# Spectral-normalised self-attention over eight image batches with scaled residual

A Trainium2 kernel in raw Bass, and a series of changes to it. Each change is traced through the code, then its result is given.

The kernel loads weights and both layouts of x, then finds the spectral norms through small matmuls, a square root and a reciprocal chain that ends in `inv_sigma`. It projects two chunks of four batches to g and f, splits each value into a high and a low part for the F32R matmuls, and forms values with the product of the h and c weights. For each of eight batches the tensor engine computes scores for the row maxima and transposed scores with the maxima subtracted, the scalar engine takes the exponential, and the tensor engine multiplies by values carrying an extra column of ones that yields the row sums. The vector engine divides by those sums, Pool or the vector engine adds x and the folded bias, and sync stores the result. Semaphores alone order the five engines, and PSUM banks are reused in turn under counts such as `max_ready`, `probs_ready` and `scaled`.

## The reference

~~~python
import numpy as np
import jax
import jax.numpy as jnp
def _softmax(x, axis=-1):
    return jax.nn.softmax(x, axis=axis)
def _gelu(x):
    return jax.nn.gelu(x, approximate=True)
def _silu(x):
    return jax.nn.silu(x)
def _sigmoid(x):
    return jax.nn.sigmoid(x)
def _layernorm(x, axis=-1, eps=1e-05):
    m = jnp.mean(x, axis=axis, keepdims=True)
    v = jnp.var(x, axis=axis, keepdims=True)
    return (x - m) / jnp.sqrt(v + eps)
def _scatter_add(tgt, idx, src, axis=0):
    return tgt.at[idx].add(src)
def _segment_sum(src, seg, n):
    return jax.ops.segment_sum(src, seg, n)
kernel_name = 'mk_conv_seq_d1_conv_nhwc256_r4_55cb96'
def setup_inputs(seed: int=0):
    np.random.seed(seed)
    _w = jnp.asarray
    def _rec_inputs():
        import jax
        import jax.numpy as jnp
        _gk = jax.random.key(seed)
        x = 7.22e-05 + 1 * jax.random.normal(jax.random.fold_in(_gk, 1), (8, 16, 16, 64), jnp.float32)
        return x
    x = _rec_inputs()
    def _L0_conv_setup():
        import jax, jax.numpy as jnp
        import numpy as np
        def _l2n(v, eps=1e-12):
            return v / (jnp.linalg.norm(v) + eps)
        def _sn(W, u):
            v = _l2n(W.T @ u)
            u_new = _l2n(W @ v)
            v = jax.lax.stop_gradient(v)
            u_new = jax.lax.stop_gradient(u_new)
            sigma = u_new @ (W @ v)
            return W / sigma
        def _conv1x1(x, W, b, u):
            return jnp.einsum('bhwc,cd->bhwd', x, _sn(W, u)) + b
        key = jax.random.key(seed)
        ks = jax.random.split(key, 14)
        B, H, W, C = (8, 16, 16, 64)
        Cq = C // 8
        s = lambda fan_in: 1.0 / np.sqrt(fan_in)
        return {'x': jax.random.normal(ks[0], (B, H, W, C), jnp.float32), 'Wf': jax.random.normal(ks[1], (C, Cq), jnp.float32) * s(C), 'bf': jnp.zeros((Cq,), jnp.float32), 'uf': jax.random.normal(ks[2], (C,), jnp.float32), 'Wg': jax.random.normal(ks[3], (C, Cq), jnp.float32) * s(C), 'bg': jnp.zeros((Cq,), jnp.float32), 'ug': jax.random.normal(ks[4], (C,), jnp.float32), 'Wh': jax.random.normal(ks[5], (C, C), jnp.float32) * s(C), 'bh': jnp.zeros((C,), jnp.float32), 'uh': jax.random.normal(ks[6], (C,), jnp.float32), 'Wc': jax.random.normal(ks[7], (C, C), jnp.float32) * s(C), 'bc': jnp.zeros((C,), jnp.float32), 'uc': jax.random.normal(ks[8], (C,), jnp.float32), 'gamma': jnp.float32(0.7)}
    _L0_conv_all = _L0_conv_setup()
    _L0_conv_in = {k: v for k, v in _L0_conv_all.items() if k in ('Wf', 'bf', 'uf', 'Wg', 'bg', 'ug', 'Wh', 'bh', 'uh', 'Wc', 'bc', 'uc', 'gamma')}
    del _L0_conv_all
    return {'x': x, 'L0_conv_Wf': _L0_conv_in['Wf'], 'L0_conv_bf': _L0_conv_in['bf'], 'L0_conv_uf': _L0_conv_in['uf'], 'L0_conv_Wg': _L0_conv_in['Wg'], 'L0_conv_bg': _L0_conv_in['bg'], 'L0_conv_ug': _L0_conv_in['ug'], 'L0_conv_Wh': _L0_conv_in['Wh'], 'L0_conv_bh': _L0_conv_in['bh'], 'L0_conv_uh': _L0_conv_in['uh'], 'L0_conv_Wc': _L0_conv_in['Wc'], 'L0_conv_bc': _L0_conv_in['bc'], 'L0_conv_uc': _L0_conv_in['uc'], 'L0_conv_gamma': _L0_conv_in['gamma']}
def reference(x, L0_conv_Wf, L0_conv_bf, L0_conv_uf, L0_conv_Wg, L0_conv_bg, L0_conv_ug, L0_conv_Wh, L0_conv_bh, L0_conv_uh, L0_conv_Wc, L0_conv_bc, L0_conv_uc, L0_conv_gamma):
    import jax
    import jax.numpy as jnp
    def _L0_conv_ref(x, Wf, bf, uf, Wg, bg, ug, Wh, bh, uh, Wc, bc, uc, gamma):
        import jax, jax.numpy as jnp
        import numpy as np
        def _l2n(v, eps=1e-12):
            return v / (jnp.linalg.norm(v) + eps)
        def _sn(W, u):
            v = _l2n(W.T @ u)
            u_new = _l2n(W @ v)
            v = jax.lax.stop_gradient(v)
            u_new = jax.lax.stop_gradient(u_new)
            sigma = u_new @ (W @ v)
            return W / sigma
        def _conv1x1(x, W, b, u):
            return jnp.einsum('bhwc,cd->bhwd', x, _sn(W, u)) + b
        B, H, W, C = x.shape
        N = H * W
        flat = lambda t: t.reshape(B, N, t.shape[-1])
        f = flat(_conv1x1(x, Wf, bf, uf))
        g = flat(_conv1x1(x, Wg, bg, ug))
        h = flat(_conv1x1(x, Wh, bh, uh))
        s = jnp.einsum('bqd,bkd->bqk', g, f)
        beta = jax.nn.softmax(s, axis=-1)
        o = jnp.einsum('bqk,bkc->bqc', beta, h)
        o = o.reshape(B, H, W, C)
        o = _conv1x1(o, Wc, bc, uc)
        return gamma * o + x
    def _gn(v, G=32, eps=1e-05):
        B_, H_, W_, C_ = v.shape
        g = v.reshape(B_, H_, W_, G, C_ // G)
        m = jnp.mean(g, axis=(1, 2, 4), keepdims=True)
        s = jnp.var(g, axis=(1, 2, 4), keepdims=True)
        return ((g - m) / jnp.sqrt(s + eps)).reshape(v.shape)
    def _ln_c(v, eps=1e-06):
        m = jnp.mean(v, axis=-1, keepdims=True)
        s = jnp.var(v, axis=-1, keepdims=True)
        return (v - m) / jnp.sqrt(s + eps)
    def _ln_t(v, eps=1e-05):
        m = jnp.mean(v, axis=-1, keepdims=True)
        s = jnp.var(v, axis=-1, keepdims=True)
        return (v - m) / jnp.sqrt(s + eps)
    def _to_tokens(v):
        B_, H_, W_, C_ = v.shape
        return v.reshape(B_, H_ * W_, C_)
    def _from_tokens(t, like):
        return t.reshape(like.shape)
    x = _L0_conv_ref(x, L0_conv_Wf, L0_conv_bf, L0_conv_uf, L0_conv_Wg, L0_conv_bg, L0_conv_ug, L0_conv_Wh, L0_conv_bh, L0_conv_uh, L0_conv_Wc, L0_conv_bc, L0_conv_uc, L0_conv_gamma)
    return x
_drawn_inputs = setup_inputs
def setup_inputs(seed=0):
    import zlib
    import numpy as np
    out = dict(_drawn_inputs(seed))
    spreads = {'L0_conv_bf': (0.0, 0.8),
     'L0_conv_bg': (0.0, 0.369),
     'L0_conv_bh': (0.0, 0.1),
     'L0_conv_bc': (0.0, 0.1)}
    factors = {'L0_conv_uh': 3.383, 'L0_conv_uc': 3.322}
    for name, (base, spread) in spreads.items():
        noise = np.random.default_rng([zlib.crc32(name.encode()), seed]).standard_normal(out[name].shape)
        drawn = base * np.exp(spread * noise) if base else spread * noise
        out[name] = jnp.asarray(drawn.astype(out[name].dtype))
    for name, factor in factors.items():
        out[name] = (out[name] * factor).astype(out[name].dtype)
    return out
~~~

## The kernel

This version passes the check below.

~~~python
from contextlib import ExitStack
import numpy as np
import concourse.bass as bass
from concourse import mybir
P = 128
B, N, C, D = 8, 256, 64, 8
CHUNKS = 2
SETS = B // CHUNKS
PAIRS = SETS // 2
J = N // P
ROWS = P // SETS
BLOCKS = ROWS // D
V1 = C + 1
EPS = 1e-12
F32 = mybir.dt.float32
F32R = mybir.dt.float32r
ALU = mybir.AluOpType
ACT = mybir.ActivationFunctionType
AX_X = mybir.AxisListType.X
COLS = {}
_at = 0
for _name, _n in (("w_fg", D), ("w_hc", C), ("u_fg", 1), ("u_hc", 1), ("norm_rhs", 8), ("half", 2), ("b_h", 1),
                  ("w_g", 2 * ROWS), ("w_f", 2 * ROWS), ("bias_g", 1), ("bias_f", 1), ("neg_level_g", 1),
                  ("neg_level_f", 1), ("gamma", 1), ("w_hT", P), ("b_c", C)):
    COLS[_name] = (_at, _at + _n)
    _at += _n
NCONST = _at
NORM_CONST = COLS["w_g"][0]
def attention(nc, xt, x, consts, out):
    x_tok = x.rearrange("(s c) (p j) f -> c p s (j f)", c=CHUNKS, j=J)
    out_tok = out.rearrange("(s c) (p j) f -> c p s (j f)", c=CHUNKS, j=J)
    with ExitStack() as ctx:
        def sb(name, shape, dt=F32):
            return ctx.enter_context(nc.sbuf_tensor(name, shape, dt))
        def bank(name):
            return ctx.enter_context(nc.psum_tensor(name, [P, 512], F32))
        def sem(name):
            return ctx.enter_context(nc.semaphore(name))
        cst = sb("cst", [P, NCONST])
        x_t = sb("x_t", [P, CHUNKS, PAIRS, N])
        x_sb = sb("x_sb", [P, CHUNKS, SETS, J, C])
        y = sb("y", [P, 2])
        junk = sb("junk", [P, D + C])
        twice_norm = sb("twice_norm", [P, 2, 4])
        root = sb("root", [P, 8])
        recip_root = sb("recip_root", [P, 8])
        newton = sb("newton", [P, 8])
        r_y = sb("r_y", [P, 2, 2])
        r_w = sb("r_w", [P, 2, 2])
        r_w1 = sb("r_w1", [P, 2, 2])
        inv_sigma = sb("inv_sigma", [P, 2, 2])
        inv_hc = sb("inv_hc", [P, 1])
        v_scale = sb("v_scale", [P, 1])
        bh_wc_row = sb("bh_wc_row", [P, C])
        bias_row = sb("bias_row", [P, C])
        bias_out = sb("bias_out", [P, C])
        w_v = sb("w_v", [P, 2, C])
        gf = sb("gf", [P, CHUNKS, 2, N])
        gf_hi = sb("gf_hi", [P, CHUNKS, 2, N], F32R)
        g_op = sb("g_op", [P, CHUNKS, N], F32R)
        f_lv = sb("f_lv", [P, CHUNKS, N], F32R)
        ident = sb("ident", [P, P])
        neg_ones = sb("neg_ones", [P, P], F32R)
        v_sb = sb("v_sb", [P, CHUNKS, PAIRS, J, 2, V1])
        row_max = sb("row_max", [P, B, J])
        max_diag = sb("max_diag", [P, 2, J, P], F32R)
        p_t = sb("p_t", [P, 3, J, N])
        r_sum = sb("r_sum", [P, B, J])
        o_sb = sb("o_sb", [P, B, J, C])
        one = nc.const_aps.tensor(1.0, [P, 1], mybir.dt.bfloat16)
        table_out = sb("table_out", [P, 2])
        ps_norm = bank("ps_norm")
        ps_gf = [bank("ps_gf0"), bank("ps_gf1")]
        ps_s = [bank("ps_s0"), bank("ps_s1")]
        ps_st = [bank("ps_st0"), bank("ps_st1")]
        ps_v = bank("ps_v")
        def const(name, lo=0, hi=P):
            a, b = COLS[name]
            return cst[lo:hi, a:b]
        norm_consts_in = sem("norm_consts_in")
        consts_in = sem("consts_in")
        xt_in = [sem("xt_in0"), sem("xt_in1")]
        x_in = [sem("x_in0"), sem("x_in1")]
        zeros_set = sem("zeros_set")
        ident_zero = sem("ident_zero")
        ident_set = sem("ident_set")
        ones_set = sem("ones_set")
        t_ready = sem("t_ready")
        y_ready = sem("y_ready")
        norm_rhs_ready = sem("norm_rhs_ready")
        norms_ready = sem("norms_ready")
        roots_ready = sem("roots_ready")
        sigma_step = sem("sigma_step")
        sigma_ready = sem("sigma_ready")
        v_scale_ready = sem("v_scale_ready")
        bias_step = sem("bias_step")
        bias_ready = sem("bias_ready")
        x_bias_ready = sem("x_bias_ready")
        wv_ready = sem("wv_ready")
        bh_wc_ready = sem("bh_wc_ready")
        bh_wc_scaled = sem("bh_wc_scaled")
        wv_copied = sem("wv_copied")
        gf_ready = sem("gf_ready")
        g_copied = [sem(f"g_copied{c}") for c in range(CHUNKS)]
        f_copied = [sem(f"f_copied{c}") for c in range(CHUNKS)]
        g_hi_ready = [sem(f"g_hi_ready{c}") for c in range(CHUNKS)]
        f_hi_ready = [sem(f"f_hi_ready{c}") for c in range(CHUNKS)]
        g_ready = [sem(f"g_ready{c}") for c in range(CHUNKS)]
        f_level_ready = [sem(f"f_level_ready{c}") for c in range(CHUNKS)]
        v_ready = sem("v_ready")
        v_copied = sem("v_copied")
        scores_ready = sem("scores_ready")
        max_ready = sem("max_ready")
        diag_ready = sem("diag_ready")
        scores_t_ready = sem("scores_t_ready")
        probs_ready = sem("probs_ready")
        out_ready = sem("out_ready")
        recip_ready = sem("recip_ready")
        scaled = sem("scaled")
        summed = sem("summed")
        last_done = sem("last_done")
        stored = sem("stored")
        block = ctx.enter_context(nc.Block())
        def set_rows(s):
            return slice(ROWS * s, ROWS * s + ROWS)
        def values(ps):
            return ps[:, :].rearrange("p (a j e f) -> p a j e f", a=PAIRS, j=J, e=2)
        norm_rhs = const("norm_rhs").rearrange("p (n a) -> p n a", n=2)
        squares = ps_norm[:, 256:264]
        bh_wc = ps_st[1][:, 0:C]
        def outputs(k):
            return ps_gf[k % 2][:, 0:2 * J * V1].rearrange("p (b j f) -> p b j f", b=2, j=J)
        def output(i, j):
            if i == B - 1:
                return [ps_norm, ps_v][j][:, 0:V1]
            return outputs(i // 2)[:, i % 2, j]
        @block.sync
        def _(sp):
            sp.dma_start(cst[:, 0:NORM_CONST], consts[:, 0:NORM_CONST]).then_inc(norm_consts_in, 16)
            sp.dma_start(cst[:, NORM_CONST:], consts[:, NORM_CONST:]).then_inc(consts_in, 16)
            sp.dma_start(x_t[:, 1], xt[:, 1]).then_inc(xt_in[1], 16)
            for c in range(CHUNKS):
                sp.dma_start(x_sb[:, c].rearrange("p s j f -> p s (j f)"), x_tok[c]).then_inc(x_in[c], 16)
            for k in range(B // 2 - 1):
                c, s = divmod(2 * k, SETS)
                sp.wait_ge(summed, k + 1)
                sp.dma_start(out_tok[c][:, s:s + 2],
                             o_sb[:, 2 * k:2 * k + 2].rearrange("p b j f -> p b (j f)")).then_inc(stored, 16)
            for i in (B - 2, B - 1):
                sp.wait_ge(last_done, J * (i - (B - 2)) + J)
                sp.dma_start(out_tok[i // SETS][:, i % SETS],
                             o_sb[:, i].rearrange("p j f -> p (j f)")).then_inc(stored, 16)
            sp.wait_ge(stored, 16 * (B // 2 + 1))
        @block.gpsimd
        def _(pool):
            pool.memset(ident[:, :], 0.0).then_inc(ident_zero, 1)
            pool.wait_ge(ident_zero, 1)
            pool.affine_select(out=ident[:, :], in_=ident[:, :], compare_op=ALU.not_equal, fill=1.0, base=0,
                               pattern=[[-1, P]], channel_multiplier=1).then_inc(ident_set, 1)
            pool.memset(v_sb[:, :, :, :, :, C:V1], 1.0).then_inc(ones_set, 1)
            pool.wait_ge(consts_in, 16)
            pool.wait_ge(sigma_ready, 1)
            pool.tensor_tensor(inv_hc[:, :], inv_sigma[:, 1, 0:1], inv_sigma[:, 1, 1:2], ALU.mult).then_inc(bias_step, 1)
            pool.wait_ge(bias_step, 1)
            pool.tensor_tensor(v_scale[:, :], inv_hc[:, :], const("gamma"), ALU.mult).then_inc(v_scale_ready, 1)
            pool.wait_ge(bh_wc_scaled, 1)
            pool.tensor_tensor(bias_row[:, :], bh_wc_row[:, :], const("b_c"), ALU.add).then_inc(bias_step, 1)
            pool.wait_ge(bias_step, 2)
            pool.tensor_scalar(bias_out[:, :], bias_row[:, :], const("gamma"), None, ALU.mult).then_inc(bias_ready, 1)
            pool.wait_ge(bias_ready, 1)
            for c in range(CHUNKS):
                pool.wait_ge(x_in[c], 16)
                xs = x_sb[:, c].rearrange("p s j f -> p (s j) f")
                pool.tensor_tensor(xs, xs, bias_out[:, :].unsqueeze(1).to_broadcast([P, SETS * J, C]),
                                   ALU.add).then_inc(x_bias_ready, 1)
            for k in range(B // 2 - 1):
                c, s = divmod(2 * k, SETS)
                pool.wait_ge(scaled, k + 1)
                pool.wait_ge(x_bias_ready, c + 1)
                pool.tensor_tensor(o_sb[:, 2 * k:2 * k + 2], o_sb[:, 2 * k:2 * k + 2], x_sb[:, c, s:s + 2],
                                   ALU.add).then_inc(summed, 1)
        @block.scalar
        def _(act):
            act.dma_start(x_t[:, 0], xt[:, 0]).then_inc(xt_in[0], 16)
            act.activation(table_out[:, 0:1], one, ACT.Sqrt)
            act.wait_ge(norms_ready, 1)
            act.activation(root[:, :], squares, ACT.Sqrt).then_inc(roots_ready, 1)
            act.activation(table_out[:, 1:2], one, ACT.Exp)
            act.wait_ge(wv_ready, 1)
            act.wait_ge(zeros_set, 1)
            for e in range(2):
                act.activation(w_v[C * e:C * e + C, e, :], ps_v[C * e:C * e + C, 0:C], ACT.Copy).then_inc(wv_copied, 1)
            act.wait_ge(sigma_ready, 1)
            def project(c, name, n, w):
                act.wait_ge(gf_ready, c + 1)
                act.activation(gf[:, c, n], ps_gf[c][:, N * n:N * n + N], ACT.Identity, bias=const(name),
                               scale=inv_sigma[:, 0, w:w + 1]).then_inc([g_copied, f_copied][n][c], 1)
            def first_part(c, n):
                act.wait_ge([g_copied, f_copied][n][c], 1)
                act.activation(gf_hi[:, c, n], gf[:, c, n], ACT.Copy).then_inc([g_hi_ready, f_hi_ready][n][c], 1)
            def copy_values(c):
                act.wait_ge(v_ready, c + 1)
                act.wait_ge(v_scale_ready, 1)
                act.activation(v_sb[:, c, :, :, :, 0:C], values([ps_v, ps_norm][c]), ACT.Copy,
                               scale=v_scale[:, 0:1]).then_inc(v_copied, 1)
            project(0, "bias_g", 0, 1)
            act.wait_ge(bh_wc_ready, 1)
            act.activation(bh_wc_row[:, :], bh_wc, ACT.Copy, scale=inv_sigma[:, 1, 1:2]).then_inc(bh_wc_scaled, 1)
            first_part(0, 0)
            project(1, "bias_f", 1, 0)
            first_part(1, 1)
            project(1, "bias_g", 0, 1)
            first_part(1, 0)
            copy_values(0)
            for i in range(B):
                act.wait_ge(scores_t_ready, i + 1)
                if i >= 3:
                    act.wait_ge(out_ready, J * (i - 2))
                act.activation(p_t[:, i % 3].rearrange("p j n -> p (j n)"), ps_st[i % 2][:, :],
                               ACT.Exp).then_inc(probs_ready, 1)
                if i == 1:
                    copy_values(1)
        @block.vector
        def _(dve):
            dve.memset(w_v[:, :, :], 0.0).then_inc(zeros_set, 1)
            dve.memset(neg_ones[:, :].bitcast(F32), -1.0).then_inc(zeros_set, 1)
            dve.wait_ge(t_ready, 1)
            dve.wait_ge(norm_consts_in, 16)
            for n, (name, lo, w) in enumerate((("w_fg", 0, D), ("w_hc", D, C))):
                dve.tensor_tensor_reduce(junk[:, lo:lo + w], ps_norm[:, lo:lo + w], const(name), 1.0, 0.0, ALU.mult,
                                         ALU.add, y[:, n:n + 1]).then_inc(y_ready, 1)
            dve.wait_ge(y_ready, 2)
            dve.tensor_tensor(norm_rhs[:, :, 0:2], const("half").unsqueeze(1).to_broadcast([P, 2, 2]),
                              y[:, :].unsqueeze(2).to_broadcast([P, 2, 2]), ALU.mult).then_inc(norm_rhs_ready, 1)
            dve.wait_ge(roots_ready, 1)
            dve.reciprocal(recip_root[:, :], root[:, :]).then_inc(sigma_step, 1)
            dve.wait_ge(sigma_step, 1)
            dve.tensor_tensor(newton[:, :], squares, recip_root[:, :], ALU.mult).then_inc(sigma_step, 1)
            dve.wait_ge(sigma_step, 2)
            dve.tensor_tensor(twice_norm[:, :, :].rearrange("p n a -> p (n a)"), newton[:, :], root[:, :],
                              ALU.add).then_inc(sigma_step, 1)
            dve.wait_ge(sigma_step, 3)
            dve.reciprocal(r_y[:, :, :], twice_norm[:, :, 0:2]).then_inc(sigma_step, 1)
            dve.wait_ge(sigma_step, 4)
            dve.scalar_tensor_tensor(out=r_w[:, :, :], in0=twice_norm[:, :, 2:4], scalar=2 * EPS, in1=r_y[:, :, :],
                                     op0=ALU.add, op1=ALU.mult).then_inc(sigma_step, 1)
            dve.wait_ge(sigma_step, 5)
            dve.tensor_scalar(r_w1[:, :, :], r_w[:, :, :], EPS, 1.0, ALU.mult, ALU.add).then_inc(sigma_step, 1)
            dve.wait_ge(sigma_step, 6)
            dve.tensor_tensor(inv_sigma[:, :, :], r_w1[:, :, :], r_w[:, :, :], ALU.mult).then_inc(sigma_ready, 1)
            dve.wait_ge(sigma_ready, 1)
            def split_f(c):
                dve.wait_ge(f_hi_ready[c], 1)
                dve.scalar_tensor_tensor(out=f_lv[:, c], in0=gf_hi[:, c, 1].bitcast(F32), scalar=const("neg_level_f"),
                                         in1=gf[:, c, 1], op0=ALU.mult, op1=ALU.add).then_inc(f_level_ready[c], 1)
            def split_g(c):
                dve.wait_ge(g_hi_ready[c], 1)
                dve.scalar_tensor_tensor(out=g_op[:, c], in0=gf_hi[:, c, 0].bitcast(F32), scalar=const("neg_level_g"),
                                         in1=gf[:, c, 0], op0=ALU.mult, op1=ALU.add).then_inc(g_ready[c], 1)
            dve.wait_ge(gf_ready, 1)
            dve.wait_ge(consts_in, 16)
            dve.tensor_scalar(gf[:, 0, 1], ps_st[0][:, 0:N], inv_sigma[:, 0, 0:1], const("bias_f"), ALU.mult,
                              ALU.add).then_inc(f_copied[0], 1)
            dve.wait_ge(f_copied[0], 1)
            dve.tensor_copy(gf_hi[:, 0, 1], gf[:, 0, 1]).then_inc(f_hi_ready[0], 1)
            split_f(0)
            split_g(0)
            def maxima(i):
                dve.wait_ge(scores_ready, i + 1)
                dve.tensor_reduce(row_max[:, i], ps_s[i % 2][:, :].rearrange("p (j n) -> p j n", j=J), AX_X,
                                  ALU.max).then_inc(max_ready, 1)
            def diagonal(i):
                dve.wait_ge(max_ready, i + 1)
                if i >= 2:
                    dve.wait_ge(scores_t_ready, i - 1)
                dve.tensor_tensor(max_diag[:, i % 2], ident[:, :].unsqueeze(1).to_broadcast([P, J, P]),
                                  row_max[:, i].unsqueeze(2).to_broadcast([P, J, P]), ALU.mult).then_inc(diag_ready, 1)
            def finish(k):
                dve.wait_ge(out_ready, J * (2 * k + 2))
                dve.reciprocal(r_sum[:, 2 * k:2 * k + 2], outputs(k)[:, :, :, C]).then_inc(recip_ready, 1)
                dve.wait_ge(recip_ready, k + 1)
                dve.tensor_tensor(o_sb[:, 2 * k:2 * k + 2], outputs(k)[:, :, :, 0:C],
                                  r_sum[:, 2 * k:2 * k + 2].unsqueeze(3).to_broadcast([P, 2, J, C]),
                                  ALU.mult).then_inc(scaled, 1)
            dve.wait_ge(ident_set, 1)
            maxima(0)
            for i in range(B):
                diagonal(i)
                if i == 0:
                    split_f(1)
                if i == 1:
                    split_g(1)
                if i + 1 < B:
                    maxima(i + 1)
                if i % 2 == 1 and i >= 3:
                    finish(i // 2 - 1)
            dve.wait_ge(x_bias_ready, CHUNKS)
            for i in (B - 2, B - 1):
                for j in range(J):
                    dve.wait_ge(out_ready, J * i + (J if i < B - 1 else j + 1))
                    dve.reciprocal(r_sum[:, i, j:j + 1], output(i, j)[:, C:V1]).then_inc(recip_ready, 1)
                    dve.wait_ge(recip_ready, B // 2 - 1 + J * (i - (B - 2)) + j + 1)
                    dve.scalar_tensor_tensor(out=o_sb[:, i, j], in0=output(i, j)[:, 0:C],
                                             scalar=r_sum[:, i, j:j + 1], in1=x_sb[:, i // SETS, i % SETS, j],
                                             op0=ALU.mult, op1=ALU.add).then_inc(last_done, 1)
        @block.tensor
        def _(pe):
            mm = nc.tensor.matmul
            for _ in range(WARM):
                mm(ps_s[0][:, 0:256], one.to_broadcast([P, P]), one.to_broadcast([P, 256]),
                   start=True, stop=True)
            pe.wait_ge(norm_consts_in, 16)
            for lo in (0, C):
                rows = (lo, lo + C)
                for u, w, col, n in (("u_fg", "w_fg", 0, D), ("u_hc", "w_hc", D, C)):
                    last = mm(ps_norm[lo:lo + C, col:col + n], const(u, *rows).to_broadcast([C, C]), const(w, *rows),
                              start=True, stop=True)
            last.then_inc(t_ready, 1)
            def project(c):
                pe.wait_ge(xt_in[c], 16)
                for n, w in enumerate(("w_g", "w_f")):
                    for a in range(PAIRS):
                        ps = ps_st[0][:, 0:N] if (c, n) == (0, 1) else ps_gf[c][:, N * n:N * n + N]
                        last = mm(ps[2 * ROWS * a:2 * ROWS * (a + 1)], const(w), x_t[:, c, a],
                                  start=True, stop=True)
                last.then_inc(gf_ready, 1)
            def values_of(c):
                if c == 0:
                    pe.wait_ge(wv_copied, 2)
                else:
                    pe.wait_ge(sigma_step, 2)
                ps = values([ps_v, ps_norm][c])
                for a in range(PAIRS):
                    for j in range(J):
                        last = mm(ps[:, a, j].rearrange("p e f -> p (e f)"), x_t[:, c, a, P * j:P * j + P],
                                  w_v[:, :, :].rearrange("p e f -> p (e f)"), start=True, stop=True)
                last.then_inc(v_ready, 1)
            def scores(i):
                c, s = divmod(i, SETS)
                pe.wait_ge(g_ready[c], 1)
                pe.wait_ge(f_level_ready[c], 1)
                if i >= 2:
                    pe.wait_ge(max_ready, i - 1)
                for j in range(J):
                    last = mm(ps_s[i % 2][:, N * j:N * j + N], g_op[set_rows(s), c, P * j:P * j + P], f_lv[set_rows(s), c],
                              start=True, stop=True)
                last.then_inc(scores_ready, 1)
            def scores_t_bank(i):
                return ps_st[i % 2][:, :].rearrange("p (k n) -> p k n", k=J)
            def scores_t(i):
                c, s = divmod(i, SETS)
                if i >= 2:
                    pe.wait_ge(probs_ready, i - 1)
                ps = scores_t_bank(i)
                for k in range(J):
                    mm(ps[:, k], f_lv[set_rows(s), c, P * k:P * k + P], g_op[set_rows(s), c], start=(k == 0), stop=False,
                       skip_group_check=True)
            def subtract_maxima(i):
                pe.wait_ge(diag_ready, i + 1)
                for j in range(J):
                    last = mm(scores_t_bank(i)[:, :, P * j:P * j + P], neg_ones[:, :],
                              max_diag[:, i % 2, j].unsqueeze(1).to_broadcast([P, J, P]), start=False,
                              stop=(j == J - 1), skip_group_check=True)
                last.then_inc(scores_t_ready, 1)
            def attend(i):
                c, s = divmod(i, SETS)
                a, e = divmod(s, 2)
                pe.wait_ge(probs_ready, i + 1)
                pe.wait_ge(v_copied, c + 1)
                if i % 2 == 0:
                    if i >= 4:
                        pe.wait_ge(scaled, i // 2 - 1)
                    else:
                        pe.wait_ge(g_copied[i // 2], 1)
                        pe.wait_ge(f_copied[i // 2], 1)
                if i == 0:
                    pe.wait_ge(ones_set, 1)
                for j in range(J):
                    for k in range(J):
                        for h in range(2):
                            at = P * j + C * h
                            last = mm(output(i, j)[C * h:C * h + C], p_t[:, i % 3, k, at:at + C],
                                      v_sb[:, c, a, k, e], start=(k == 0), stop=(k == J - 1))
                    last.then_inc(out_ready, 1)
            pe.wait_ge(norm_rhs_ready, 1)
            for n in range(2):
                last = mm(squares[:, 4 * n:4 * n + 4], y[:, n:n + 1].to_broadcast([P, P]), norm_rhs[:, n],
                          start=True, stop=True)
            last.then_inc(norms_ready, 1)
            pe.wait_ge(consts_in, 16)
            project(0)
            mm(ps_v[:, 0:C], const("w_hT", C, P), const("w_hc", C, P), start=True, stop=True).then_inc(wv_ready, 1)
            mm(bh_wc, const("b_h", C, P).to_broadcast([C, P]), const("w_hc", C, P), start=True,
               stop=True).then_inc(bh_wc_ready, 1)
            project(1)
            values_of(0)
            pe.wait_ge(zeros_set, 2)
            scores(0)
            scores(1)
            scores_t(0)
            values_of(1)
            scores(2)
            pe.wait_ge(bh_wc_scaled, 1)
            for i in range(B):
                subtract_maxima(i)
                if i >= 1:
                    attend(i - 1)
                if i + 1 < B:
                    scores_t(i + 1)
                if i + 3 < B:
                    scores(i + 3)
            attend(B - 1)
WARM = 15
def pack_constants(Wf, bf, uf, Wg, bg, ug, Wh, bh, uh, Wc, bc, uc, gamma):
    z = np.zeros((P, NCONST), np.float32)
    def col(name):
        return z[:, COLS[name][0]:COLS[name][1]]
    col("w_fg")[:C], col("w_fg")[C:] = Wf, Wg
    col("w_hc")[:C], col("w_hc")[C:] = Wh, Wc
    col("u_fg")[:, 0] = np.concatenate([uf, ug])
    col("u_hc")[:, 0] = np.concatenate([uh, uc])
    for n, u in enumerate((uf, ug, uh, uc)):
        col("norm_rhs")[C * (n % 2):C * (n % 2) + C, 4 * (n // 2) + 2 + n % 2] = u
    col("half")[:C, 0] = 1.0
    col("half")[C:, 1] = 1.0
    col("bias_g")[:, 0] = np.tile(bg, P // D)
    col("bias_f")[:, 0] = np.tile(bf, P // D)
    part = np.arange(P) // D % BLOCKS
    col("neg_level_g")[:, 0] = np.where(part // 2 == 1, -1.0, 0.0)
    col("neg_level_f")[:, 0] = np.where(part % 2 == 1, -1.0, 0.0)
    col("gamma")[:] = gamma
    col("b_h")[C:, 0] = bh
    for e in range(2):
        rows, cols = slice(C * e, C * e + C), slice(ROWS * e, ROWS * e + ROWS)
        col("w_g")[rows, cols] = np.tile(Wg, (1, BLOCKS))
        col("w_f")[rows, cols] = np.tile(Wf, (1, BLOCKS))
        col("w_hT")[C:, C * e:C * e + C] = Wh.T
    col("b_c")[:] = bc
    return z
def kernel(**inputs):
    import numpy as _np
    import concourse.bacc as _bacc
    from concourse.bass_utils import run_bass_kernel_spmd as _run
    a = {k.replace("L0_conv_", ""): _np.asarray(v) for k, v in inputs.items()}
    x = a.pop("x")
    shape = x.shape
    xt = x.reshape(PAIRS, 2, CHUNKS, P, J, C).transpose(1, 5, 2, 0, 4, 3).reshape(P, CHUNKS, PAIRS, N)
    arrays = {"in_xt": _np.ascontiguousarray(xt), "in_x": _np.ascontiguousarray(x.reshape(B, N, C)),
              "in_consts": pack_constants(**a)}
    nc = _bacc.Bacc("TRN2", target_bir_lowering=False, num_devices=1)
    args = [nc.dram_tensor(k, v.shape, F32, kind="ExternalInput").ap() for k, v in arrays.items()]
    out = nc.dram_tensor("out", (B, N, C), F32, kind="ExternalOutput").ap()
    attention(nc, *args, out)
    r = _run(nc, [arrays], core_ids=[0])
    return r.results[0]["out"].reshape(shape)
~~~

## The check

Each version is built for the chip and then run in the instruction-level simulator with its race detector on. The run must end, and the outputs must be finite and agree with the reference within bounds. A version can fail by a data race (a PSUM bank conflict among them), a semaphore race, a deadlock, NaN or inf, wrong values, a read of memory that it has not written, or a refusal by the build. The simulator fills memory that was never written with NaN and refuses most reads of bytes that still belong to an earlier tile.

## Change 1, to the kernel above

~~~diff
--- before.py
+++ after.py
@@ -320,15 +320,14 @@
                 pe.wait_ge(xt_in[c], 16)
                 for n, w in enumerate(("w_g", "w_f")):
                     for a in range(PAIRS):
-                        ps = ps_st[0][:, 0:N] if (c, n) == (0, 1) else ps_gf[c][:, N * n:N * n + N]
-                        last = mm(ps[2 * ROWS * a:2 * ROWS * (a + 1)], const(w), x_t[:, c, a],
+                        last = mm(ps_gf[c][2 * ROWS * a:2 * ROWS * (a + 1), N * n:N * n + N], const(w), x_t[:, c, a],
                                   start=True, stop=True)
                 last.then_inc(gf_ready, 1)
             def values_of(c):
                 if c == 0:
                     pe.wait_ge(wv_copied, 2)
                 else:
-                    pe.wait_ge(sigma_step, 2)
+                    pe.wait_ge(bias_step, 1)
                 ps = values([ps_v, ps_norm][c])
                 for a in range(PAIRS):
                     for j in range(J):
~~~

The change moves the chunk 0 f projection from ps_st[0] into the second half of ps_gf[0], and makes values_of(1) wait on bias_step instead of sigma_step. Two things are to be checked: whether the tensor_scalar that fills gf[:, 0, 1] reads the columns project(0) writes, and whether bias_step at 1 implies that every read of squares in ps_norm has finished before values_of(1) overwrites that bank.

Every matmul of `project(0)` now writes `ps_gf[0]`: g fills columns 0 to 255, f fills 256 to 511, and the last one raises `gf_ready`. The Vector engine waits `dve.wait_ge(gf_ready, 1)` and then runs `dve.tensor_scalar(gf[:, 0, 1], ps_st[0][:, 0:N], ...)`, which the diff leaves alone. The other matmuls into `ps_st[0]` belong to `scores_t` and `subtract_maxima`. They stand behind `scores(0)`, which waits `f_level_ready[0]`, and that is raised by `split_f(0)`, queued behind this same `tensor_scalar`. So the 256 columns it reads have never been written, while the f projection in `ps_gf[0]` goes unread.

The other wait holds. `squares` is read by the Sqrt activation, awaited through `roots_ready`, and by the `newton` product, which brings `sigma_step` to 2. `sigma_ready` comes after `sigma_step` at 6, and Pool raises `bias_step` to 1 only after `pool.wait_ge(sigma_ready, 1)`. Both reads of `squares` are over before `ps_norm` is overwritten. The version fails on the read of unwritten `ps_st[0]`.

Verdict: it reads memory that it has not written, or goes out of bounds.

Result: the version read memory that it had not written, or went out of bounds.

~~~text
RuntimeError: Attempt to read data for psum tensor ps_st0 (id: 6) accessed memory that's uninitialized
~~~

## Change 2, to the kernel above

~~~diff
--- before.py
+++ after.py
@@ -59,6 +59,7 @@
         gf_hi = sb("gf_hi", [P, CHUNKS, 2, N], F32R)
         g_op = sb("g_op", [P, CHUNKS, N], F32R)
         f_lv = sb("f_lv", [P, CHUNKS, N], F32R)
+        f_op = sb("f_op", [P, SETS, CHUNKS, N], F32R)
         ident = sb("ident", [P, P])
         neg_ones = sb("neg_ones", [P, P], F32R)
         v_sb = sb("v_sb", [P, CHUNKS, PAIRS, J, 2, V1])
@@ -107,6 +108,7 @@
         f_hi_ready = [sem(f"f_hi_ready{c}") for c in range(CHUNKS)]
         g_ready = [sem(f"g_ready{c}") for c in range(CHUNKS)]
         f_level_ready = [sem(f"f_level_ready{c}") for c in range(CHUNKS)]
+        f_ready = [[sem(f"f_ready{c}{s}") for s in range(SETS)] for c in range(CHUNKS)]
         v_ready = sem("v_ready")
         v_copied = sem("v_copied")
         scores_ready = sem("scores_ready")
@@ -121,8 +123,6 @@
         last_done = sem("last_done")
         stored = sem("stored")
         block = ctx.enter_context(nc.Block())
-        def set_rows(s):
-            return slice(ROWS * s, ROWS * s + ROWS)
         def values(ps):
             return ps[:, :].rearrange("p (a j e f) -> p a j e f", a=PAIRS, j=J, e=2)
         norm_rhs = const("norm_rhs").rearrange("p (n a) -> p n a", n=2)
@@ -198,6 +198,11 @@
             def first_part(c, n):
                 act.wait_ge([g_copied, f_copied][n][c], 1)
                 act.activation(gf_hi[:, c, n], gf[:, c, n], ACT.Copy).then_inc([g_hi_ready, f_hi_ready][n][c], 1)
+            def place_f(c, s):
+                rows = slice(ROWS * s, ROWS * s + ROWS)
+                act.wait_ge(f_level_ready[c], 1)
+                act.wait_ge(zeros_set, 3)
+                act.activation(f_op[rows, s, c], f_lv[rows, c], ACT.Copy).then_inc(f_ready[c][s], 1)
             def copy_values(c):
                 act.wait_ge(v_ready, c + 1)
                 act.wait_ge(v_scale_ready, 1)
@@ -208,9 +213,12 @@
             act.activation(bh_wc_row[:, :], bh_wc, ACT.Copy, scale=inv_sigma[:, 1, 1:2]).then_inc(bh_wc_scaled, 1)
             first_part(0, 0)
             project(1, "bias_f", 1, 0)
+            place_f(0, 1)
             first_part(1, 1)
+            place_f(0, 2)
             project(1, "bias_g", 0, 1)
             first_part(1, 0)
+            place_f(0, 3)
             copy_values(0)
             for i in range(B):
                 act.wait_ge(scores_t_ready, i + 1)
@@ -218,12 +226,20 @@
                     act.wait_ge(out_ready, J * (i - 2))
                 act.activation(p_t[:, i % 3].rearrange("p j n -> p (j n)"), ps_st[i % 2][:, :],
                                ACT.Exp).then_inc(probs_ready, 1)
+                if i == 0:
+                    place_f(1, 0)
                 if i == 1:
+                    place_f(1, 1)
                     copy_values(1)
+                if i == 2:
+                    place_f(1, 2)
+                if i == 3:
+                    place_f(1, 3)
         @block.vector
         def _(dve):
             dve.memset(w_v[:, :, :], 0.0).then_inc(zeros_set, 1)
             dve.memset(neg_ones[:, :].bitcast(F32), -1.0).then_inc(zeros_set, 1)
+            dve.memset(f_op[:, :, :, :].bitcast(F32), 0.0).then_inc(zeros_set, 1)
             dve.wait_ge(t_ready, 1)
             dve.wait_ge(norm_consts_in, 16)
             for n, (name, lo, w) in enumerate((("w_fg", 0, D), ("w_hc", D, C))):
@@ -265,6 +281,8 @@
             dve.tensor_copy(gf_hi[:, 0, 1], gf[:, 0, 1]).then_inc(f_hi_ready[0], 1)
             split_f(0)
             split_g(0)
+            dve.wait_ge(f_level_ready[0], 1)
+            dve.tensor_copy(f_op[0:ROWS, 0, 0], f_lv[0:ROWS, 0]).then_inc(f_ready[0][0], 1)
             def maxima(i):
                 dve.wait_ge(scores_ready, i + 1)
                 dve.tensor_reduce(row_max[:, i], ps_s[i % 2][:, :].rearrange("p (j n) -> p j n", j=J), AX_X,
@@ -338,11 +356,11 @@
             def scores(i):
                 c, s = divmod(i, SETS)
                 pe.wait_ge(g_ready[c], 1)
-                pe.wait_ge(f_level_ready[c], 1)
+                pe.wait_ge(f_ready[c][s], 1)
                 if i >= 2:
                     pe.wait_ge(max_ready, i - 1)
                 for j in range(J):
-                    last = mm(ps_s[i % 2][:, N * j:N * j + N], g_op[set_rows(s), c, P * j:P * j + P], f_lv[set_rows(s), c],
+                    last = mm(ps_s[i % 2][:, N * j:N * j + N], g_op[:, c, P * j:P * j + P], f_op[:, s, c],
                               start=True, stop=True)
                 last.then_inc(scores_ready, 1)
             def scores_t_bank(i):
@@ -353,7 +371,7 @@
                     pe.wait_ge(probs_ready, i - 1)
                 ps = scores_t_bank(i)
                 for k in range(J):
-                    mm(ps[:, k], f_lv[set_rows(s), c, P * k:P * k + P], g_op[set_rows(s), c], start=(k == 0), stop=False,
+                    mm(ps[:, k], f_op[:, s, c, P * k:P * k + P], g_op[:, c], start=(k == 0), stop=False,
                        skip_group_check=True)
             def subtract_maxima(i):
                 pe.wait_ge(diag_ready, i + 1)
@@ -377,10 +395,8 @@
                     pe.wait_ge(ones_set, 1)
                 for j in range(J):
                     for k in range(J):
-                        for h in range(2):
-                            at = P * j + C * h
-                            last = mm(output(i, j)[C * h:C * h + C], p_t[:, i % 3, k, at:at + C],
-                                      v_sb[:, c, a, k, e], start=(k == 0), stop=(k == J - 1))
+                        last = mm(output(i, j), p_t[:, i % 3, k, P * j:P * j + P],
+                                  v_sb[:, c, a, k, e], start=(k == 0), stop=(k == J - 1))
                     last.then_inc(out_ready, 1)
             pe.wait_ge(norm_rhs_ready, 1)
             for n in range(2):
@@ -394,21 +410,21 @@
                stop=True).then_inc(bh_wc_ready, 1)
             project(1)
             values_of(0)
-            pe.wait_ge(zeros_set, 2)
+            pe.wait_ge(zeros_set, 3)
             scores(0)
             scores(1)
-            scores_t(0)
-            values_of(1)
-            scores(2)
-            pe.wait_ge(bh_wc_scaled, 1)
             for i in range(B):
+                if i == 1:
+                    pe.wait_ge(bh_wc_scaled, 1)
+                scores_t(i)
+                if i == 0:
+                    values_of(1)
+                if i + 2 < B:
+                    scores(i + 2)
+                if i >= 2:
+                    attend(i - 2)
                 subtract_maxima(i)
-                if i >= 1:
-                    attend(i - 1)
-                if i + 1 < B:
-                    scores_t(i + 1)
-                if i + 3 < B:
-                    scores(i + 3)
+            attend(B - 2)
             attend(B - 1)
 WARM = 15
 def pack_constants(Wf, bf, uf, Wg, bg, ug, Wh, bh, uh, Wc, bc, uc, gamma):
~~~

The change copies each set's f rows into a zero-padded f_op so score matmuls contract over all 128 partitions, merges attend's two half matmuls, and reorders the tensor engine's loop. Two things are to be checked: whether every f_op block is zeroed and then filled before scores and scores_t read it, and whether the new order of scores_t, scores, attend and subtract_maxima leaves no circular wait.

The third `zeros_set` increment comes from `dve.memset(f_op[:, :, :, :].bitcast(F32), 0.0)`. `place_f` waits `zeros_set` at 3 and `f_level_ready[c]` before writing its 32 rows, and its calls fill seven blocks, (0, 1) to (0, 3) and (1, 0) to (1, 3). The Vector engine copies block (0, 0) after `f_level_ready[0]`, raised by an instruction behind the memset on a queue that the Trainium skill's page "PSUM — Partial Sum Buffer" calls strict FIFO. `scores(i)` waits `f_ready[c][s]`, and `scores_t(i)` is queued behind `scores(i)`. All eight blocks are zeroed and filled before either reads them.

`scores(4)` in iteration 2 needs `place_f(1, 0)`, which follows exponential 0 and so `subtract_maxima(0)` of iteration 0. `scores(5)` to `scores(7)` keep that two-iteration lead. `attend(i - 2)` needs exponential i - 2, fed two iterations earlier.

`finish(0)` needs `attend(1)` of iteration 3, which needs nothing later than `maxima(3)` from the Vector engine, already past. `attend(4)` in iteration 6 then finds `scaled` at 1. No circle forms.

Verdict: it passes the check.

Result: the version passed the check.

## Change 3, to the kernel above

~~~diff
--- before.py
+++ after.py
@@ -74,6 +74,7 @@
         ps_s = [bank("ps_s0"), bank("ps_s1")]
         ps_st = [bank("ps_st0"), bank("ps_st1")]
         ps_v = bank("ps_v")
+        OUT_BANKS = (ps_gf[0], ps_gf[1], ps_v)
         def const(name, lo=0, hi=P):
             a, b = COLS[name]
             return cst[lo:hi, a:b]
@@ -128,12 +129,12 @@
         norm_rhs = const("norm_rhs").rearrange("p (n a) -> p n a", n=2)
         squares = ps_norm[:, 256:264]
         bh_wc = ps_st[1][:, 0:C]
-        def outputs(k):
-            return ps_gf[k % 2][:, 0:2 * J * V1].rearrange("p (b j f) -> p b j f", b=2, j=J)
         def output(i, j):
-            if i == B - 1:
-                return [ps_norm, ps_v][j][:, 0:V1]
-            return outputs(i // 2)[:, i % 2, j]
+            if (i, j) == (B - 1, 0):
+                return ps_norm[:, 0:V1]
+            return OUT_BANKS[i % len(OUT_BANKS)][:, V1 * j:V1 * j + V1]
+        def out_sums(i):
+            return OUT_BANKS[i % len(OUT_BANKS)][:, 0:J * V1].rearrange("p (j f) -> p j f", j=J)[:, :, C]
         @block.sync
         def _(sp):
             sp.dma_start(cst[:, 0:NORM_CONST], consts[:, 0:NORM_CONST]).then_inc(norm_consts_in, 16)
@@ -175,7 +176,7 @@
                                    ALU.add).then_inc(x_bias_ready, 1)
             for k in range(B // 2 - 1):
                 c, s = divmod(2 * k, SETS)
-                pool.wait_ge(scaled, k + 1)
+                pool.wait_ge(scaled, 2 * k + 2)
                 pool.wait_ge(x_bias_ready, c + 1)
                 pool.tensor_tensor(o_sb[:, 2 * k:2 * k + 2], o_sb[:, 2 * k:2 * k + 2], x_sb[:, c, s:s + 2],
                                    ALU.add).then_inc(summed, 1)
@@ -203,6 +204,11 @@
                 act.wait_ge(v_scale_ready, 1)
                 act.activation(v_sb[:, c, :, :, :, 0:C], values([ps_v, ps_norm][c]), ACT.Copy,
                                scale=v_scale[:, 0:1]).then_inc(v_copied, 1)
+            def scale(i):
+                act.wait_ge(recip_ready, i + 1)
+                for j in range(J):
+                    last = act.activation(o_sb[:, i, j], output(i, j)[:, 0:C], ACT.Copy, scale=r_sum[:, i, j:j + 1])
+                last.then_inc(scaled, 1)
             project(0, "bias_g", 0, 1)
             act.wait_ge(bh_wc_ready, 1)
             act.activation(bh_wc_row[:, :], bh_wc, ACT.Copy, scale=inv_sigma[:, 1, 1:2]).then_inc(bh_wc_scaled, 1)
@@ -220,6 +226,8 @@
                                ACT.Exp).then_inc(probs_ready, 1)
                 if i == 1:
                     copy_values(1)
+                if i >= 2:
+                    scale(i - 2)
         @block.vector
         def _(dve):
             dve.memset(w_v[:, :, :], 0.0).then_inc(zeros_set, 1)
@@ -275,13 +283,9 @@
                     dve.wait_ge(scores_t_ready, i - 1)
                 dve.tensor_tensor(max_diag[:, i % 2], ident[:, :].unsqueeze(1).to_broadcast([P, J, P]),
                                   row_max[:, i].unsqueeze(2).to_broadcast([P, J, P]), ALU.mult).then_inc(diag_ready, 1)
-            def finish(k):
-                dve.wait_ge(out_ready, J * (2 * k + 2))
-                dve.reciprocal(r_sum[:, 2 * k:2 * k + 2], outputs(k)[:, :, :, C]).then_inc(recip_ready, 1)
-                dve.wait_ge(recip_ready, k + 1)
-                dve.tensor_tensor(o_sb[:, 2 * k:2 * k + 2], outputs(k)[:, :, :, 0:C],
-                                  r_sum[:, 2 * k:2 * k + 2].unsqueeze(3).to_broadcast([P, 2, J, C]),
-                                  ALU.mult).then_inc(scaled, 1)
+            def invert_sums(i):
+                dve.wait_ge(out_ready, J * (i + 1))
+                dve.reciprocal(r_sum[:, i], out_sums(i)).then_inc(recip_ready, 1)
             dve.wait_ge(ident_set, 1)
             maxima(0)
             for i in range(B):
@@ -292,17 +296,22 @@
                     split_g(1)
                 if i + 1 < B:
                     maxima(i + 1)
-                if i % 2 == 1 and i >= 3:
-                    finish(i // 2 - 1)
+                if i >= 2:
+                    invert_sums(i - 2)
             dve.wait_ge(x_bias_ready, CHUNKS)
-            for i in (B - 2, B - 1):
-                for j in range(J):
-                    dve.wait_ge(out_ready, J * i + (J if i < B - 1 else j + 1))
-                    dve.reciprocal(r_sum[:, i, j:j + 1], output(i, j)[:, C:V1]).then_inc(recip_ready, 1)
-                    dve.wait_ge(recip_ready, B // 2 - 1 + J * (i - (B - 2)) + j + 1)
-                    dve.scalar_tensor_tensor(out=o_sb[:, i, j], in0=output(i, j)[:, 0:C],
-                                             scalar=r_sum[:, i, j:j + 1], in1=x_sb[:, i // SETS, i % SETS, j],
-                                             op0=ALU.mult, op1=ALU.add).then_inc(last_done, 1)
+            invert_sums(B - 2)
+            dve.wait_ge(recip_ready, B - 1)
+            def scale_and_add(i, j):
+                dve.scalar_tensor_tensor(out=o_sb[:, i, j], in0=output(i, j)[:, 0:C], scalar=r_sum[:, i, j:j + 1],
+                                         in1=x_sb[:, i // SETS, i % SETS, j], op0=ALU.mult,
+                                         op1=ALU.add).then_inc(last_done, 1)
+            for j in range(J):
+                scale_and_add(B - 2, j)
+            for j in range(J):
+                dve.wait_ge(out_ready, J * (B - 1) + j + 1)
+                dve.reciprocal(r_sum[:, B - 1, j:j + 1], output(B - 1, j)[:, C:V1]).then_inc(recip_ready, 1)
+                dve.wait_ge(recip_ready, B + j)
+                scale_and_add(B - 1, j)
         @block.tensor
         def _(pe):
             mm = nc.tensor.matmul
@@ -367,12 +376,11 @@
                 a, e = divmod(s, 2)
                 pe.wait_ge(probs_ready, i + 1)
                 pe.wait_ge(v_copied, c + 1)
-                if i % 2 == 0:
-                    if i >= 4:
-                        pe.wait_ge(scaled, i // 2 - 1)
-                    else:
-                        pe.wait_ge(g_copied[i // 2], 1)
-                        pe.wait_ge(f_copied[i // 2], 1)
+                if i < 2:
+                    pe.wait_ge(g_copied[i], 1)
+                    pe.wait_ge(f_copied[i], 1)
+                if i >= len(OUT_BANKS):
+                    pe.wait_ge(scaled, i - len(OUT_BANKS) + 1)
                 if i == 0:
                     pe.wait_ge(ones_set, 1)
                 for j in range(J):
~~~

The change rotates attention outputs over three banks, including ps_v, inverts sums per batch on the vector engine, and scales batches 0 to 5 on the scalar engine. Two things are to be checked: whether attend's waits on v_copied and scaled cover the last read of each bank in OUT_BANKS before reuse, and whether the new counts of recip_ready and scaled match every wait without a circular dependency.

Batch i uses bank i mod 3 of `(ps_gf[0], ps_gf[1], ps_v)`; only output (7, 0) goes to `ps_norm`. Batches 0 and 1 wait `g_copied[i]` and `f_copied[i]`. Batch 2 takes `ps_v`, last read by `copy_values(0)`, which `v_copied` at 1 covers; `v_copied` at 2 covers `ps_norm`. From batch 3 on, `attend` waits `scaled` at i - 2, raised by the second activation of `scale(i - 3)`. The Trainium skill's page "PSUM — Partial Sum Buffer" calls ScalarE's queue strict FIFO, and `scale` itself waited for the reciprocal through `recip_ready`. Every reuse is ordered.

`recip_ready` gains six in the loop, a seventh for batch 6, then reaches 8 and 9, meeting the waits `i + 1`, `B - 1` and `B + j`. `scaled` ends at 6; Pool waits 2, 4, 6 and `attend` at most 5. `last_done` reaches 2 and 4.

In round i, `scale(i - 2)` needs `invert_sums(i - 2)`, which needs `attend(i - 2)` of tensor round i - 1. That needs exponential i - 2 and `scale(i - 5)`, and the `subtract_maxima(i - 1)` ahead of it needs `diagonal(i - 1)`, all from earlier rounds, so no circle forms.

Verdict: it passes the check.

Result: the version passed the check.

## Change 4, on top of change 2

~~~diff
--- before.py
+++ after.py
@@ -304,10 +304,6 @@
             maxima(0)
             for i in range(B):
                 diagonal(i)
-                if i == 0:
-                    split_f(1)
-                if i == 1:
-                    split_g(1)
                 if i + 1 < B:
                     maxima(i + 1)
                 if i % 2 == 1 and i >= 3:
@@ -415,7 +411,7 @@
             scores(1)
             for i in range(B):
                 if i == 1:
-                    pe.wait_ge(bh_wc_scaled, 1)
+                    pe.wait_ge(bias_step, 2)
                 scores_t(i)
                 if i == 0:
                     values_of(1)
~~~

The change removes the split_f(1) and split_g(1) calls from the vector engine's loop and makes the tensor engine wait on bias_step instead of bh_wc_scaled before scores_t(1). Two things are to be checked: whether bias_step at 2 implies that bh_wc in ps_st[1] has been read, and whether f_lv[:, 1] and g_op[:, 1] are written and f_level_ready[1] and g_ready[1] raised.

Pool raises `bias_step` first with `inv_hc` and second with `bias_row`, and the second stands behind `pool.wait_ge(bh_wc_scaled, 1)`. The activation that reads `bh_wc` raises that semaphore, so `bias_step` at 2 means `ps_st[1]` has been read. Nothing on Pool's way there waits for the tensor engine's loop, so this wait is met.

The increments of `f_level_ready[c]` and `g_ready[c]` sit inside `split_f(c)` and `split_g(c)`. The calls that remain are `split_f(0)` and `split_g(0)`, so both chunk 1 semaphores stay at 0. After its first exponential the scalar engine enters `place_f(1, 0)` and halts on `act.wait_ge(f_level_ready[1], 1)`.

The tensor engine finishes iterations 0 and 1, and in iteration 2 `scores(4)` halts on `pe.wait_ge(g_ready[c], 1)` with c = 1. `scores_ready` is then 4, and the Vector engine's `maxima(4)` needs 5. `finish(0)` stands behind it, so `scaled` stays 0, Pool waits for 1, and sync waits for `summed` at 1. No engine can move.

Verdict: it deadlocks.

Result: the version deadlocked.

~~~text
DeadlockException: Deadlock detected!
simulate(): machine quiescent with 8 timeline(s) still parked — deadlock:
  Core 0: ACT is stuck at I-140 (EventSemaphore, just before kernel.py:205): f_level_ready1 (Sem137) is 0 and must be >= 1. Nothing found on this core adds to it.
  Core 0: PE is stuck at I-361 (EventSemaphore, just before kernel.py:359): g_ready1 (Sem135) is 0 and must be >= 1. Nothing found on this core adds to it.
  Core 0: DVE is stuck at I-230 (TensorReduce, kernel.py:288): scores_ready (Sem148) is 4 and must be >= 5. PE I-363 (Matmult, kernel.py:359) would add 1, but comes 2 instructions after I-361, where PE is stuck; 3 more instructions would add to it.
[cut]
~~~

## Change 5, on top of change 3

~~~diff
--- before.py
+++ after.py
@@ -12,6 +12,7 @@
 BLOCKS = ROWS // D
 V1 = C + 1
 EPS = 1e-12
+BY_POOL = 5
 F32 = mybir.dt.float32
 F32R = mybir.dt.float32r
 ALU = mybir.AluOpType
@@ -57,6 +58,7 @@
         w_v = sb("w_v", [P, 2, C])
         gf = sb("gf", [P, CHUNKS, 2, N])
         gf_hi = sb("gf_hi", [P, CHUNKS, 2, N], F32R)
+        neg_hi = sb("neg_hi", [P, N])
         g_op = sb("g_op", [P, CHUNKS, N], F32R)
         f_lv = sb("f_lv", [P, CHUNKS, N], F32R)
         ident = sb("ident", [P, P])
@@ -119,7 +121,7 @@
         recip_ready = sem("recip_ready")
         scaled = sem("scaled")
         summed = sem("summed")
-        last_done = sem("last_done")
+        summed_last = sem("summed_last")
         stored = sem("stored")
         block = ctx.enter_context(nc.Block())
         def set_rows(s):
@@ -142,16 +144,14 @@
             sp.dma_start(x_t[:, 1], xt[:, 1]).then_inc(xt_in[1], 16)
             for c in range(CHUNKS):
                 sp.dma_start(x_sb[:, c].rearrange("p s j f -> p s (j f)"), x_tok[c]).then_inc(x_in[c], 16)
-            for k in range(B // 2 - 1):
+            for k in range(B // 2):
                 c, s = divmod(2 * k, SETS)
-                sp.wait_ge(summed, k + 1)
+                sp.wait_ge(summed, min(2 * k + 2, BY_POOL))
+                if 2 * k + 2 > BY_POOL:
+                    sp.wait_ge(summed_last, J * (2 * k + 2 - BY_POOL))
                 sp.dma_start(out_tok[c][:, s:s + 2],
                              o_sb[:, 2 * k:2 * k + 2].rearrange("p b j f -> p b (j f)")).then_inc(stored, 16)
-            for i in (B - 2, B - 1):
-                sp.wait_ge(last_done, J * (i - (B - 2)) + J)
-                sp.dma_start(out_tok[i // SETS][:, i % SETS],
-                             o_sb[:, i].rearrange("p j f -> p (j f)")).then_inc(stored, 16)
-            sp.wait_ge(stored, 16 * (B // 2 + 1))
+            sp.wait_ge(stored, 16 * (B // 2))
         @block.gpsimd
         def _(pool):
             pool.memset(ident[:, :], 0.0).then_inc(ident_zero, 1)
@@ -170,16 +170,18 @@
             pool.tensor_scalar(bias_out[:, :], bias_row[:, :], const("gamma"), None, ALU.mult).then_inc(bias_ready, 1)
             pool.wait_ge(bias_ready, 1)
             for c in range(CHUNKS):
+                if c == 1:
+                    pool.wait_ge(g_hi_ready[1], 2)
+                    pool.tensor_tensor(g_op[:, 1], gf[:, 1, 0], neg_hi[:, :], ALU.add).then_inc(g_ready[1], 1)
                 pool.wait_ge(x_in[c], 16)
                 xs = x_sb[:, c].rearrange("p s j f -> p (s j) f")
                 pool.tensor_tensor(xs, xs, bias_out[:, :].unsqueeze(1).to_broadcast([P, SETS * J, C]),
                                    ALU.add).then_inc(x_bias_ready, 1)
-            for k in range(B // 2 - 1):
-                c, s = divmod(2 * k, SETS)
-                pool.wait_ge(scaled, 2 * k + 2)
+            for i in range(BY_POOL):
+                c, s = divmod(i, SETS)
+                pool.wait_ge(scaled, i + 1)
                 pool.wait_ge(x_bias_ready, c + 1)
-                pool.tensor_tensor(o_sb[:, 2 * k:2 * k + 2], o_sb[:, 2 * k:2 * k + 2], x_sb[:, c, s:s + 2],
-                                   ALU.add).then_inc(summed, 1)
+                pool.tensor_tensor(o_sb[:, i], o_sb[:, i], x_sb[:, c, s], ALU.add).then_inc(summed, 1)
         @block.scalar
         def _(act):
             act.dma_start(x_t[:, 0], xt[:, 0]).then_inc(xt_in[0], 16)
@@ -217,6 +219,9 @@
             first_part(1, 1)
             project(1, "bias_g", 0, 1)
             first_part(1, 0)
+            act.wait_ge(g_hi_ready[1], 1)
+            act.activation(neg_hi[:, :], gf_hi[:, 1, 0].bitcast(F32), ACT.Copy,
+                           scale=const("neg_level_g")).then_inc(g_hi_ready[1], 1)
             copy_values(0)
             for i in range(B):
                 act.wait_ge(scores_t_ready, i + 1)
@@ -226,7 +231,7 @@
                                ACT.Exp).then_inc(probs_ready, 1)
                 if i == 1:
                     copy_values(1)
-                if i >= 2:
+                if 2 <= i < BY_POOL + 2:
                     scale(i - 2)
         @block.vector
         def _(dve):
@@ -286,27 +291,26 @@
             def invert_sums(i):
                 dve.wait_ge(out_ready, J * (i + 1))
                 dve.reciprocal(r_sum[:, i], out_sums(i)).then_inc(recip_ready, 1)
+            split_f(1)
             dve.wait_ge(ident_set, 1)
             maxima(0)
             for i in range(B):
                 diagonal(i)
-                if i == 0:
-                    split_f(1)
-                if i == 1:
-                    split_g(1)
                 if i + 1 < B:
                     maxima(i + 1)
                 if i >= 2:
                     invert_sums(i - 2)
             dve.wait_ge(x_bias_ready, CHUNKS)
-            invert_sums(B - 2)
-            dve.wait_ge(recip_ready, B - 1)
             def scale_and_add(i, j):
                 dve.scalar_tensor_tensor(out=o_sb[:, i, j], in0=output(i, j)[:, 0:C], scalar=r_sum[:, i, j:j + 1],
                                          in1=x_sb[:, i // SETS, i % SETS, j], op0=ALU.mult,
-                                         op1=ALU.add).then_inc(last_done, 1)
-            for j in range(J):
-                scale_and_add(B - 2, j)
+                                         op1=ALU.add).then_inc(summed_last, 1)
+            for i in range(BY_POOL, B - 1):
+                if i >= B - 2:
+                    invert_sums(i)
+                dve.wait_ge(recip_ready, i + 1)
+                for j in range(J):
+                    scale_and_add(i, j)
             for j in range(J):
                 dve.wait_ge(out_ready, J * (B - 1) + j + 1)
                 dve.reciprocal(r_sum[:, B - 1, j:j + 1], output(B - 1, j)[:, C:V1]).then_inc(recip_ready, 1)
~~~

The change forms g_op[:, 1] on Pool from a scalar-engine neg_hi, moves split_f(1) earlier, and divides the final additions between Pool and the vector engine at BY_POOL. Two things are to be checked: whether g_hi_ready[1] at 2 orders neg_hi and gf[:, 1, 0] before Pool's addition, and whether the scaled, recip_ready, summed and summed_last counts meet every wait in attend, Pool, vector and sync.

`first_part(1, 0)` reads `gf[:, 1, 0]` after `g_copied[1]`, writes `gf_hi[:, 1, 0]` and brings `g_hi_ready[1]` to 1. The scalar engine waits for that 1, writes `neg_hi` as the high part times 0 or -1, and brings it to 2. Pool waits for 2, adds `gf[:, 1, 0]` and raises `g_ready[1]`. With the loop's `split_g(1)` gone, Pool is the one writer of `g_op[:, 1]`. Pool's earlier waits end at `bh_wc_scaled` and `x_in[0]`, neither of which needs the tensor loop, so `scores(4)` gets its operand. Its other operand comes from `split_f(1)`, which waits only for `f_hi_ready[1]`, raised before the scalar engine's loop.

`scale(0)` to `scale(4)` bring `scaled` to 5. Pool waits 1 to 5, and `attend(7)`, the largest, waits 5. `recip_ready` reaches 6 in the loop, 7 for batch 6, then 8 and 9, matching `i + 1` and `B + j`.

Pool brings `summed` to 5, and batches 5, 6 and 7 give `summed_last` 2 each. Sync waits `summed` 2, 4, 5, 5 and `summed_last` 2 and 6, then 64 on `stored` from four stores. Every count is reached.

Verdict: it passes the check.

Result: the version passed the check.
